# A change to a kernel

A Trainium2 kernel in Tile. Each change is traced through the code before it is run; then its result is given, and at the end why.

## The inputs

From the reference program:

~~~python
kernel_name = 'mk_adj_preln_d4_adj_256_f066d0'
~~~

The reference program's inputs, by name, type and shape:

~~~text
x: float32 [128, 64, 256]
adj: float32 [64, 64]
L0_gnn_Wg0: float32 [256, 256]
L0_gnn_bg0: float32 [256]
L0_gnn_Wg1: float32 [256, 256]
L0_gnn_bg1: float32 [256]
L0_gnn_Wih: float32 [4, 1024, 256]
L0_gnn_Whh: float32 [4, 1024, 256]
L0_gnn_bih: float32 [4, 1024]
L0_gnn_bhh: float32 [4, 1024]
L1_gnn_W1: float32 [512, 256]
L1_gnn_b1: float32 [512]
L1_gnn_g1: float32 [512]
L1_gnn_be1: float32 [512]
L1_gnn_W2: float32 [256, 512]
L1_gnn_b2: float32 [256]
L1_gnn_g2: float32 [256]
L1_gnn_be2: float32 [256]
L2_gnn_W: float32 [3, 256, 256]
L2_gnn_bias: float32 [256]
L3_gnn_Wqkv: float32 [256, 768]
L3_gnn_Wo: float32 [256, 256]
~~~

## The kernel

This version passes the check below. Parts that the changes do not touch are left out, as marked.

~~~python
from contextlib import ExitStack
import concourse.bass as bass
import concourse.tile as tile
from concourse import mybir
from concourse.bass import ts
from concourse.masks import make_identity
from concourse._compat import with_exitstack
F32 = mybir.dt.float32
AF = mybir.ActivationFunctionType
ALU = mybir.AluOpType
AX = mybir.AxisListType
P = 128
# ... lines 13 to 15 left out
def kernel_body(ctx: ExitStack, tc: tile.TileContext, a: dict, out: bass.AP):
# ... lines 17 to 21 left out
    SUP = 512
# ... lines 23 to 38 left out
    const = ctx.enter_context(tc.tile_pool(name="const", bufs=1))
# ... lines 40 to 52 left out
    def new_banks(**n):
        for scope, _ in reversed(list(banks.values())):
            scope.close()
        banks.clear()
        for name, bufs in n.items():
            scope = ExitStack()
            banks[name] = scope, scope.enter_context(tc.tile_pool(
                name=name, bufs=bufs, space=bass.MemoryType.PSUM, reuse_waits="tile"))
    def bank(pool="psum"):
        return banks[pool][1].tile([P, 512], F32, tag="ps", name="ps")
    new_banks(psum=8)
# ... lines 64 to 119 left out
    def row_sums():
        nc.vector.reduce_sum(rs_col, adj_bd, axis=AX.X)
        nc.vector.tensor_scalar_mul(rsb, con["bg0"], rs_col)
        ps = bank()
# ... lines 124 to 155 left out
    def normalize(dd):
        ps = bank()
        nc.tensor.matmul(ps[:, :P], ones, dd, start=True, stop=True)
        nc.vector.scalar_tensor_tensor(ahT, ahT, deg[:, 3:4], ps[:, :P], op0=ALU.mult, op1=ALU.mult)
    def bcast_q(t):
        return t[:, None, :].to_broadcast([P, Q, t.shape[1]])
    def norm_of(pool, src):
# ... lines 163 to 170 left out
        nc.vector.scalar_tensor_tensor(rn[:, 1, :], mv[:, :, 0], -1.0, rn[:, 0, :],
                                       op0=ALU.mult, op1=ALU.mult)
        return rn
    def normalize_relu(h, src, rn):
        for q in range(Q):
            nc.scalar.activation(h[:, q, :], src[:, q, :], AF.Relu,
                                 bias=rn[:, 1, q : q + 1], scale=rn[:, 0, q : q + 1])
# ... lines 178 to 182 left out
    def aggregate(pool, h, mT, tag, bufs=None):
        g = pool.tile([P, KC, SUP], F32, tag=tag, name=tag, bufs=bufs)
        for c in range(KC):
            p_ = bank()
# ... lines 187 to 190 left out
    def to_token_major(src, add, dst):
        for q2 in range(0, Q, 2):
            p_ = bank().rearrange("p (q d) -> p q d", q=2)
# ... lines 194 to 196 left out
            nc.vector.tensor_add(dst[:, q2 : q2 + 2, :], add[:, q2 : q2 + 2, :], p_)
# ... lines 198 to 254 left out
    ROUND, HALF = 10.0, SUP // 2
    with tc.tile_pool(name="pa", bufs=2) as pa, tc.tile_pool(name="pax", bufs=3) as pax:
        events, wih0, made = [], [], []
        def graph_part(s):
            t0, v = ROUND * s, {}
            def at(t, fn, *args):
                events.append((t0 + t, len(events), fn, args))
# ... lines 262 to 278 left out
            def shift(qs):
                nc.vector.scalar_tensor_tensor(v["rn"][:, 1, qs], v["mv"][:, qs, 0], -1.0,
                                               v["rn"][:, 0, qs], op0=ALU.mult, op1=ALU.mult)
            def relu(q):
                nc.scalar.activation(v["h"][:, q, :], v["xt"][:, q, :], AF.Relu,
                                     bias=v["rn"][:, 1, q : q + 1], scale=v["rn"][:, 0, q : q + 1])
            def aggregate0(g, h, c):
                if c == 0:
                    v[g] = pa.tile([P, KC, SUP], F32, tag=g, name=g)
                p_ = v["p", g, c] = bank()
# ... lines 289 to 293 left out
            def weigh(k):
                p_ = v["W", k] = bank().rearrange("p (q d) -> p q d", q=2)
# ... lines 296 to 307 left out
            def g_(c, n):
                return v["g1"][:, c, ts(n, HALF)]
            def sums(k):
                if k == 0:
                    v["t"] = pa.tile([P, 4, HALF], F32, tag="t", name="t")
# ... lines 313 to 315 left out
            def product(name, j):
                new = ("q", name) not in v
                if new:
                    v["q", name] = bank()[:, :HALF]
# ... lines 320 to 322 left out
            def begun(o, n, name):
                if name == "c":
                    v["h2"] = pa.tile([P, KC, SUP], F32, tag="h2", name="h2")
                nc.vector.scalar_tensor_tensor(
                    v["h2"][:, o, ts(n, HALF)].rearrange("p (q n) -> p q n", q=2),
                    rs_row[:, None, :].to_broadcast([P, 2, P]), con["bg1"][:, o : o + 1],
                    v["q", name].rearrange("p (q n) -> p q n", q=2), op0=ALU.mult, op1=ALU.add)
            def add(o, n, name):
                h2 = v["h2"][:, o, ts(n, HALF)]
                nc.vector.tensor_add(h2, h2, v["q", name])
            def direct(o):
                p_ = bank()
# ... lines 335 to 339 left out
                nc.vector.scalar_tensor_tensor(
                    v["h2"][:, o, :].rearrange("p (q n) -> p q n", q=Q), bcast_q(rs_row),
                    con["bg1"][:, o : o + 1], p_.rearrange("p (q n) -> p q n", q=Q),
                    op0=ALU.mult, op1=ALU.add)
# ... lines 344 to 392 left out
            at(late + 0.9, add, 0, 0, "a")
            at(late + 2.3, begun, 1, 1, "b")
            at(late + 2.7, begun, 0, 1, "a")
            at(late + 4.0, add, 0, 1, "b")
            at(late + 4.4, add, 1, 1, "a")
# ... lines 398 to 422 left out
        for _, _, fn, args in sorted(events, key=lambda e: e[:2]):
            fn(*args)
# ... lines 425 to 434 left out
    class First:
        def __init__(self, s, pool="psum"):
# ... lines 437 to 440 left out
        def turn(self, k):
# ... lines 442 to 444 left out
            v["T", k] = bank(self.pool).rearrange("p (q d) -> p q d", q=2)
# ... lines 446 to 473 left out
        def relu(self, q):
            v = self.v
            nc.scalar.activation(v["h"][:, q, :], v["xt"][:, q, :], AF.Relu,
                                 bias=v["rn"][:, 1, q : q + 1], scale=v["rn"][:, 0, q : q + 1])
        def agg(self, c):
# ... lines 479 to 481 left out
            v["p", c] = bank(self.pool)
# ... lines 483 to 492 left out
    def at(t, fn, *args):
        events.append((t, len(events), fn, args))
# ... lines 495 to 522 left out
    def gate(t0, st, j, l, w, gi, fn):
# ... lines 524 to 526 left out
        def product(bank_, k):
            if bank_ not in r:
                r[bank_] = bank()
            first_ = (bank_, k) in (("a", 1), ("b", 5), ("c", 2))
# ... lines 531 to 533 left out
            nc.tensor.matmul(wide(p_[:, :N]), wih[0][:, OF[k], gi, :], x_,
                             start=first_, stop=(j == 0), skip_group_check=True)
# ... lines 536 to 545 left out
        def act(n, hc, bank_=None):
            m = gi * KC + hc
            to = r["G"][:, :, hc, :N] if n is None else slot(n, hc)
            nc.scalar.activation(to, r[bank_][:, :N] if bank_ else to, fn,
                                 bias=lbias[:, l, m : m + 1])
        def add(n, hc, bank_):
# ... lines 552 to 559 left out
        at(t0 + 3.1, add, 0, 0, "c")
        at(t0 + 4, copy, nc.vector.tensor_copy, 1, 1, "b")
        at(t0 + 6, copy, nc.scalar.copy, 1, 0, "a")
        at(t0 + 10, add, 1, 1, "a")
        at(t0 + 11, act, 1, 1)
        at(t0 + 12, add, 1, 0, "b")
# ... lines 566 to 568 left out
    def both(fn, st, *tiles):
        def one(n):
            fn(*((t["G"] if isinstance(t, dict) and "G" in t else st["c"])[:, n, :, : st["N"]]
# ... lines 572 to 575 left out
    def step(t0, st, j, last, l, w, short_next):
# ... lines 577 to 582 left out
        for name, gi, fn in GATES:
            if j or name != "f":
                g[name], end[name] = gate(t, st, j, l, w, gi, fn)
# ... lines 586 to 664 left out
    def begin(s, t_load, t_turn=None, t_stats=None, t_relu=None, t_agg=None):
# ... lines 666 to 683 left out
        for when, fn in ((t_load, f.load), (t_turn, turned), (t_stats, stats), (t_relu, relus), (t_agg, aggs)):
            if when:
                at(t + when, fn)
# ... lines 687 to 695 left out
    for _, _, fn, args in sorted(events, key=lambda e: e[:2]):
        fn(*args)
    lstm.close()
    def bn_coeffs(name, co, stats, c):
# ... lines 700 to 702 left out
        scale, shift, v = (co[:, k, c : c + 1] for k in range(3))
        nc.gpsimd.tensor_add(v, mv[:, 1:2], eps)
        nc.gpsimd.tensor_tensor(v, v, mhalf[:, :1], ALU.pow)
        nc.gpsimd.tensor_mul(scale, v, prm[:, 1, c : c + 1])
        nc.gpsimd.tensor_mul(shift, mv[:, 0:1], scale)
        nc.gpsimd.tensor_sub(shift, prm[:, 2, c : c + 1], shift)
    co1 = const.tile([P, 3, HC], F32, tag="co1", name="co1")
    co2 = const.tile([P, 3, KC], F32, tag="co2", name="co2")
    spare = ctx.enter_context(tc.tile_pool(name="spare", bufs=1, reuse_waits="tile"))
    hbuf = [spare.tile([P, KC, GRP], F32, tag="hS", name="hS"), *hT]
    with tc.tile_pool(name="pz", bufs=1, reuse_waits="tile") as pz:
# ... lines 714 to 721 left out
        new_banks(gates=5, rest=3)
# ... lines 723 to 725 left out
        def at(t, fn, *args):
            events.append((t, len(events), fn, args))
        def half(i, g):
            t0, r = GATE * (2 * i + g), {}
            z = {(n, o): zslot(2 * i + n, 2 * g + o) for n in range(2) for o in range(2)}
            def product(name, j):
                new = name not in r
                if new:
                    r[name] = bank("gates")
# ... lines 735 to 740 left out
            def evict(n, o, name):
                m = 2 * g + o
                nc.scalar.activation(z[n, o], r[name], AF.Identity, bias=con["bn1"][:, 0, m : m + 1])
            def add(n, o, name):
# ... lines 745 to 756 left out
            for t, fn, n, o, name in (((2.6, evict, 0, 0, "a"), (3.3, add, 0, 0, "c"),
                                       (3.45, evict, 1, 1, "b"), (4.35, evict, 1, 0, "a"),
                                       (5.2, add, 1, 0, "b"), (6.02, add, 1, 1, "a"),
                                       (late_a + 0.9, evict, 0, 1, "a")) if end else
                                      ((2.75, evict, 0, 0, "a"), (3.5, add, 0, 0, "c"),
                                       (4.5, evict, 1, 1, "b"), (5.35, evict, 1, 0, "a"),
                                       (7.1, add, 1, 0, "b"), (7.95, add, 1, 1, "a"),
                                       (GATE + 1.9, evict, 0, 1, "a"))):
                at(t0 + t, fn, n, o, name)
# ... lines 766 to 800 left out
        def second_product(i):
# ... lines 802 to 806 left out
            def relu(n, c, shared=False):
                if shared:
                    nc.vector.tensor_scalar(z(n, c), z(n, c), co1[:, 0, c : c + 1],
                                            co1[:, 1, c : c + 1], op0=ALU.mult, op1=ALU.add)
                    nc.vector.tensor_scalar_max(z(n, c), z(n, c), 0.0)
                else:
                    nc.scalar.activation(z(n, c), z(n, c), AF.Relu, bias=co1[:, 1, c : c + 1],
                                         scale=co1[:, 0, c : c + 1])
# ... lines 815 to 833 left out
            def product(name, j, ks=(0, 1)):
                new = name not in banks
                if new:
                    banks[name] = bank("gates" if i % 2 else "rest")
# ... lines 838 to 843 left out
            def evict(to, o, name):
                nc.scalar.activation(to, banks[name], AF.Identity, bias=con["bn2"][:, 0, o : o + 1])
            def add(to, src, name):
# ... lines 847 to 851 left out
            def at(t, fn, *args):
                events.append((t0 + slot * t, len(events), fn, args))
            def at_us(t, fn, *args):
                events.append((B + t, len(events), fn, args))
            if i < 2:
# ... lines 857 to 877 left out
                at_us((20.1, 25.6)[i], evict, y(0, 0), 0, "a")
                at_us((20.85, 26.2)[i], add, y(0, 0), y(0, 0), "c")
                at_us((22.6, 26.9)[i], stats, 0, 0)
                at_us((22.1, 26.8)[i], evict, y(1, 1), 1, "b")
                at_us((22.8, 30.1)[i], lambda: evict(sum_of("T2", 0), 0, "a"))
                at(7 if i == 0 else 5, product, "a", 6)
            else:
                for k, (n, c) in enumerate(((0, 1), (0, 3), (0, 0), (0, 2), (1, 0), (1, 2), (1, 1), (1, 3))):
                    at(-4 + 0.5 * k if i == 2 else (-6.3, -5.8, -5.3, -4.4, -3.9, -3.4, -2.4, -1.9)[k],
                       relu, n, c)
                for k, engine in enumerate((nc.vector, nc.gpsimd)):
                    for name, t in (("T1", -0.7 if i == 2 else -2.8), ("T3", 0.1), ("T2", 0.6), ("T4", 1.6)):
                        at(t, sums, name, k, engine)
                for t, name, j in ((0, "c", 2), (1, "a", 1), (3, "b", 5), (5, "a", 6)):
                    at(t, product, name, j)
                at(2.2, evict, y(0, 0), 0, "a")
                at(3.1, add, y(0, 0), y(0, 0), "c")
                at(3.6, stats, 0, 0)
                at(4, evict, y(1, 1), 1, "b")
                at(6, lambda: evict(sum_of("T2", 0), 0, "a"))
            for t, name, j in ((9, "a", 7), (11, "b", 3), (13, "a", 4)):
                at(t, product, name, j)
            at(10, lambda: add(y(1, 1), y(1, 1), "a"))
            at(10.5, stats, 1, 1)
            at(12, lambda: add(y(1, 0), sum_of("T2", 0), "b"))
            at(12.5, stats, 1, 0)
            at(14.2, lambda: evict(y(0, 1), 1, "a"))
            at(15, stats, 0, 1)
            if i == NS // 2 - 1:
                for c in range(KC):
                    at((12.7, 15.1)[c], bn_coeffs, "bn2", co2, st2, c)
        def emit(until):
            now = [e for e in events if e[0] < until]
            events[:] = [e for e in events if e[0] >= until]
            for _, _, fn, args in sorted(now, key=lambda e: e[:2]):
                fn(*args)
        for i in range(NS // 2):
            second_product(i)
        emit(B + 18.0)
        front.close()
        last.close()
        late = ctx.enter_context(tc.tile_pool(name="late", bufs=1, side="right", reuse_waits="tile"))
        adj4 = load_const("adj4", parts_d, [P, 4, P], late)
        adj3, smask = adj4[:, 0:3, :], adj4[:, 3, :]
        wl2 = late.tile([P, 7, 3, P], F32, tag="wl2", name="wl2")
        for o in range(2):
            for c in range(2):
                nc.sync.dma_start(wl2[:, 2 * o + c], a["W"].rearrange(
                    "m (c p) (o n) -> o c p m n", c=2, o=2)[o, c])
        bl2 = row_bcast("bl2", a["bias"], D, late)
        wqk = late.tile([P, KC, D], F32, tag="wqk", name="wqk")
        aqk = late.tile([P, 7, P], F32, tag="aqk", name="aqk")
        wvo = late.tile([P, KC, D], F32, tag="wvo", name="wvo")
        wqkv = weight("wqkv", a["Wqkv"], late)
        wo = weight("wo", a["Wo"], late)
        for k in range(4):
            if k != 2:
                at(B + 60 + 5.16 * k, weight_sum, wl2, k)
        with tc.tile_pool(name="tp", bufs=2, reuse_waits="tile") as tp_:
            tp.append(tp_)
            emit(1e9)
        new_banks(psum=8)
        wT = late.tile([P, 3 * KC, D], F32, tag="wT", name="wT")
        for k in range(3):
            p_ = bank().rearrange("p (d c) -> p d c", d=KC)
            for d in range(KC):
                for c in range(KC):
                    nc.tensor.transpose(p_[:, d, ts(c, P)], wqkv[:, c, ts(k * KC + d, P)], ident)
            nc.scalar.copy(wT[:, k * KC : (k + 1) * KC, :], p_)
        def weight_product(left, right, to):
            p_ = bank().rearrange("p (c m) -> p c m", c=KC)
            for c in range(KC):
                for d in range(KC):
                    nc.tensor.matmul(p_[:, c, :], wT[:, left * KC + d, ts(c, P)], right[:, d, :],
                                     start=(d == 0), stop=(d == KC - 1))
            nc.scalar.copy(to, p_)
        weight_product(0, wT[:, KC : 2 * KC, :], wqk)
        def qk_weights(k):
            if k < 4:
                o, c = divmod(k, 2)
# ... lines 958 to 964 stand in the diff
            tc.tile_pool(name="pc1", bufs=1, reuse_waits="tile") as pc1:
        events = []
        def rest(s, at, only_pair, t_T, t_n, t_G, t_W, t_sums, t_Y, t_relu3, t_h, t_QH, t_S, t_soft, t_E, t_O, end):
            first_, v = s == 0, {}
            y = [yslot(s, c) for c in range(KC)]
            def two(p_):
                return p_.rearrange("p (q d) -> p q d", q=2)
            def q2s(k):
                return slice(2 * k, 2 * k + 2)
            def load():
# ... lines 975 to 986 stand in the diff
                    v["T2"] = [two(bank()) for _ in range(2)]
                for q in range(Q):
                    nc.tensor.transpose(v["T2"][q // 2][:, q % 2, ts(c, P)], y[c][:, ts(q, P)], ident)
            def turn(k):
                if k == 0:
                    v["x2"] = pc.tile([P, Q, D], F32, tag="x2", name="x2", bufs=3)
                v["T"] = two(bank())
                for q in range(2):
                    for c in range(KC):
                        nc.tensor.transpose(v["T"][:, q, ts(c, P)], y[c][:, ts(2 * k + q, P)], ident)
            def turned(k):
                nc.vector.tensor_add(v["x2"][:, q2s(k)], v["x1"][:, q2s(k)], v["T2"][k] if first_ else v["T"])
            def norm(src, tag, halves, t_rows, t_relu):
                def new():
                    v["st"] = pc.tile([P, Q, 6], F32, tag="ln_st", name="ln_st", bufs=4)
                    v["mv"] = pc.tile([P, Q, 2], F32, tag="ln_mv", name="ln_mv", bufs=4)
                    v["rn"] = pc.tile([P, 2, Q], F32, tag="ln_rn", name="ln_rn", bufs=4)
                    v[tag] = pc.tile([P, Q, D], F32, tag=tag, name=tag)
                def stats(q):
                    nc.vector.bn_stats(v["st"][:, q, :], v[src][:, q, :])
                    nc.vector.bn_aggr(v["mv"][:, q, :], v["st"][:, q, :])
                def root(qs):
                    rn, nm = v["rn"][:, 0, qs], v["rn"][:, 1, qs]
                    nc.vector.tensor_scalar_add(rn, v["mv"][:, qs, 1], EPS)
                    nc.vector.tensor_scalar_mul(nm, v["mv"][:, qs, 0], -1.0)
                    nc.gpsimd.tensor_tensor(rn, rn, mhalf[:, : qs.stop - qs.start], ALU.pow)
                    nc.gpsimd.tensor_mul(nm, nm, rn)
                def relu(q):
                    nc.scalar.activation(v[tag][:, q, :], v[src][:, q, :], AF.Relu,
                                         bias=v["rn"][:, 1, q : q + 1], scale=v["rn"][:, 0, q : q + 1])
                at(min(t_rows) - 0.01, new)
                for q in range(Q):
                    at(t_rows[q // 2] + 0.6 * (q % 2), stats, q)
                for k, qs in enumerate((q2s(0), q2s(1)) if halves else (slice(0, Q),)):
                    at(t_relu[k] - 1.5, root, qs)
                    for q in range(qs.start, qs.stop):
                        at(t_relu[k] + 0.6 * (q - qs.start), relu, q)
            def biased(q):
                nc.gpsimd.tensor_add(v["x2"][:, q, :], v["x2"][:, q, :], bl2)
            def graphs3(c, k):
                if "ag" not in v:
                    v["ag"] = pc.tile([P, KC, 3, SUP], F32, tag="ag3", name="ag3")
                half = [bank()[:, : 6 * T].rearrange("p (q k n) -> p q k n", q=2, k=3)
                        for _ in range(2)]
                for q in range(2):
                    for b in range(2):
                        r = slice(b * T, (b + 1) * T)
                        nc.tensor.matmul(half[b][:, q], v["h2"][r, 2 * k + q, ts(c, P)], adj3[r, :, r],
                                         start=True, stop=True)
                for b in range(2):
                    copy = nc.vector.tensor_copy if b else nc.scalar.copy
                    to = v["ag"][:, c, :, 2 * k * P : (2 * k + 2) * P]
                    copy(to.rearrange("p k (q n) -> p q k n", q=2)[:, :, :, b * T : (b + 1) * T], half[b])
            def g_(c, n):
                return v["ag"][:, c, :, ts(n, HALF)]
            def gsum(k):
                if k == 0:
                    v["t2"] = late.tile([P, 3 * KC, D], F32, tag="wT", name="tg")
                t1, t2 = v["t2"][:, 0:3], v["t2"][:, 3:6]
                if k == 0:
                    nc.gpsimd.tensor_sub(t1, g_(0, 1), g_(0, 0))
                elif k == 1:
                    nc.gpsimd.tensor_sub(g_(0, 1), g_(1, 1), g_(0, 1))
                elif k == 2:
                    nc.gpsimd.tensor_add(t2, g_(0, 1), g_(0, 0))
                else:
                    nc.gpsimd.tensor_sub(g_(1, 0), g_(1, 0), t2)
# ... lines 1054 to 1060 stand in the diff
                    for m in range(3):
                        nc.tensor.matmul(v["g", name][:, p_, :], x_[:, m, ts(p_, P)], wl2[:, OF[j], m, :],
                                         start=new and p_ == m == 0,
                                         stop=m == 2 and (name, j) in (("a", 4), ("b", 3), ("c", 2)),
                                         skip_group_check=True)
            def gdirect(k, q):
                if q == 0:
                    v["W"] = two(bank())
                for o in range(KC):
                    for c in range(KC):
                        for m in range(3):
                            nc.tensor.matmul(v["W"][:, q, ts(o, P)], v["ag"][:, c, m, ts(2 * k + q, P)],
                                             wl2[:, 2 * o + c, m, :], start=(c == 0 and m == 0),
                                             stop=(c == KC - 1 and m == 2))
                if q:
                    if k == 0:
                        v["x3"] = pc.tile([P, Q, D], F32, tag="x3", name="x3", bufs=4)
                    nc.vector.tensor_add(v["x3"][:, q2s(k)], v["x2"][:, q2s(k)], v["W"])
            def w_(x, o, n):
                return v[x][:, q2s(n), ts(o, P)]
            def gevict(o, n, name):
                if (o, n) == (0, 0):
                    v["x3"] = pc.tile([P, Q, D], F32, tag="x3", name="x3", bufs=4)
                nc.vector.tensor_add(w_("x3", o, n), w_("x2", o, n), v["g", name])
            def gadd(o, n, name):
                nc.vector.tensor_add(w_("x3", o, n), w_("x3", o, n), v["g", name])
            def h3(c):
                if c == 0:
                    v["h3T"] = pc.tile([P, KC, SUP], F32, tag="h3T", name="h3T")
                p_ = bank()
                for q in range(Q):
                    nc.tensor.transpose(p_[:, ts(q, P)], v["h3"][:, q, ts(c, P)], ident)
                v["h", c] = p_
            def h3_copy(c):
                nc.vector.tensor_copy(v["h3T"][:, c, :], v["h", c])
            def b_(c, n):
                return v["h3T"][:, c, ts(n, HALF)]
            def qsum(k):
                if k == 1:
                    v["t"] = sums_of.tile([P, 3, 512], F32, tag="th", name="tq").rearrange(
                        "p k (n c) -> p (k n) c", c=HALF)
                t = v["t"]
                nc.gpsimd.tensor_sub(t[:, k], *(None, (b_(0, 1), b_(0, 0)), (b_(1, 1), t[:, 1]),
                                                (b_(1, 1), b_(0, 1)), (b_(1, 0), t[:, 2]))[k])
            def c_(o, n):
                return v["qk"][:, o, ts(n, HALF)]
# ... lines 1107 to 1113 stand in the diff
                nc.tensor.matmul(v["q", name], aqk[:, OF[j], :], x_, start=new,
                                 stop=(name, j) in (("a", 4), ("b", 3), ("c", 2)), skip_group_check=True)
            def qcopy(o, n, name):
                nc.scalar.copy(c_(o, n), v["q", name])
            def qadd(o, n, name):
                nc.vector.tensor_add(c_(o, n), c_(o, n), v["q", name])
            def qdirect(o):
                if o == 0:
                    v["qk"] = late.tile([P, KC, 3 * D], F32, tag="wqkv", name="qk")[:, :, :SUP]
                p_ = bank()
                for c in range(KC):
                    nc.tensor.matmul(p_, wqk[:, c, ts(o, P)], v["h3T"][:, c, :],
                                     start=(c == 0), stop=(c == KC - 1))
                nc.scalar.copy(v["qk"][:, o, :], p_)
            def hv(q):
                if q == 0:
                    v["hw"] = pc.tile([P, Q, D], F32, tag="hw", name="hw")
                if q % 2 == 0:
                    v["H"] = two(bank())
                for c in range(KC):
                    nc.tensor.matmul(v["H"][:, q % 2, :], v["h3T"][:, c, ts(q, P)], wvo[:, c, :],
                                     start=(c == 0), stop=(c == KC - 1))
            def hv_copy(k):
                nc.scalar.copy(v["hw"][:, q2s(k)], v["H"])
            def scores():
                v["S"] = bank()
                for q in range(Q):
                    for c in range(KC):
                        nc.tensor.matmul(v["S"][:, ts(q, P)], v["qk"][:, c, ts(q, P)],
                                         v["h3T"][:, c, ts(q, P)], start=(c == 0), stop=(c == KC - 1))
            def masked():
                v["sc"] = pc1.tile([P, Q, P], F32, tag="sc", name="sc")
                nc.vector.scalar_tensor_tensor(v["sc"], v["S"].rearrange("p (q n) -> p q n", q=Q),
                                               D ** -0.5, bcast_q(smask), op0=ALU.mult, op1=ALU.add)
            def largest():
                v["mx"] = pc.tile([P, 3, Q], F32, tag="mx", name="mx")
                nc.vector.tensor_reduce(v["mx"][:, 0, :], v["sc"], AX.X, ALU.max, negate=True)
            def exps(q):
                nc.scalar.activation(v["sc"][:, q, :], v["sc"][:, q, :], AF.Exp,
                                     bias=v["mx"][:, 0, q : q + 1], accum_out=v["mx"][:, 1, q : q + 1])
            def turn_e(qs):
                if qs.start == 0:
                    v["eT"] = pc1.tile([P, SUP], F32, tag="eT", name="eT")
                v["E"] = bank()
                for q in range(qs.start, qs.stop):
                    nc.tensor.transpose(v["E"][:, ts(q, P)], v["sc"][:, q, :], ident)
            def turned_e(qs):
                c = slice(qs.start * P, qs.stop * P)
                nc.vector.tensor_copy(v["eT"][:, c], v["E"][:, c])
                nc.vector.reciprocal(v["mx"][:, 2, qs], v["mx"][:, 1, qs])
            def attend(k):
                v["O", k] = two(bank())
                for q in range(2):
                    nc.tensor.matmul(v["O", k][:, q, :], v["eT"][:, ts(2 * k + q, P)],
                                     v["hw"][:, 2 * k + q, :], start=True, stop=True)
            def attended(k):
                for q in range(2 * k, 2 * k + 2):
                    nc.vector.scalar_tensor_tensor(v["x3"][:, q, :], v["O", k][:, q % 2, :],
                                                   v["mx"][:, 2, q : q + 1], v["x3"][:, q, :],
                                                   op0=ALU.mult, op1=ALU.add)
                if end:
                    nc.sync.dma_start(out_r[s, :, q2s(k)], v["x3"][:, q2s(k)])
                elif k:
# ... lines 1177 to 1183 stand in the diff
                else:
                    at(t_T + 0.1 * k, turn, k)
                at(t_T + 0.1 * k + 0.01, turned, k)
            if first_:
                norm("x2", "h2", True, (t_T + 0.455, t_T + 1.8), (t_T + 3.2, t_T + 4.6))
# ... lines 1189 to 1195 stand in the diff
                    at(t_T + 7 + 0.7 * k, biased, k)
            else:
                for t, (name, j) in zip(t_W, (("c", 2), ("a", 1), ("b", 5), ("a", 6), ("b", 3), ("a", 7), ("a", 4))):
# ... lines 1199 to 1208 stand in the diff
            for c in range(KC):
                at(t_h + 0.04 * c, h3, c)
                at(t_h + 0.45 * (c + 1), h3_copy, c)
            if not end:
                for k in range(1, 5):
                    at(t_h + 1.1 + 0.35 * k, qsum, k)
                u = 0.43
                for k, (name, j) in ((0, ("c", 2)), (1, ("a", 1)), (4, ("b", 5)), (5, ("a", 6)),
                                     (8, ("b", 3)), (9, ("a", 7)), (13, ("a", 4))):
# ... lines 1218 to 1225 stand in the diff
                at(t_QH + 10.1 * u, qadd, 1, 1, "a")
                at(t_QH + 10.2 * u, qadd, 0, 1, "b")
                at(t_QH + 14.1 * u, qcopy, 1, 0, "a")
                at(t_QH + 16 * u, hv_copy, 1)
            else:
                for o in range(KC):
                    at(t_QH[0] + 1.7 * o, qdirect, o)
                for q in range(Q):
                    at(t_QH[1 + q], hv, q)
                for k in range(2):
                    at(t_QH[2 + 2 * k] + 0.75, hv_copy, k)
            at(t_S, scores)
            at(t_S + 2, masked)
            at(t_soft, largest)
            for q in range(Q):
                at(t_soft + (0.7 if s % 2 or only_pair == NP - 1 else 2.1) + 0.6 * q, exps, q)
            for k, qs in enumerate((q2s(0), q2s(1)) if end else (slice(0, Q),)):
                at(t_E + 0.2 * k, turn_e, qs)
                at(t_E + 0.2 * k + 0.1, turned_e, qs)
            for k in range(2):
                at(t_O + 0.86 * k, attend, k)
                at(t_O + 0.86 * k + 0.9, attended, k)
        for i in range(NP):
            t0, first_, end = PERIOD * i, i == 0, i == NP - 1
# ... lines 1250 to 1256 stand in the diff
                at(-7.6, weight_product, 2, wo, wvo)
                at(17.0, weight_sum, wl2, 2)
# ... lines 1259 to 1265 stand in the diff
        for _, _, fn, args in sorted(events, key=lambda e: e[:2]):
            fn(*args)
    new_banks()
def kernel(x, adj, L0_gnn_Wg0, L0_gnn_bg0, L0_gnn_Wg1, L0_gnn_bg1, L0_gnn_Wih, L0_gnn_Whh,
           L0_gnn_bih, L0_gnn_bhh, L1_gnn_W1, L1_gnn_b1, L1_gnn_g1, L1_gnn_be1, L1_gnn_W2,
           L1_gnn_b2, L1_gnn_g2, L1_gnn_be2, L2_gnn_W, L2_gnn_bias, L3_gnn_Wqkv, L3_gnn_Wo):
    import numpy as np
    import concourse.bacc as bacc
    from concourse.bass_utils import run_bass_kernel_spmd as run
    def cols(v):
        v = np.asarray(v)
        v = v.reshape(*v.shape[:-1], -1, P)
        return np.moveaxis(v, -1, 0)
    laid = {
        "x": x, "adj": adj, "adjT": np.asarray(adj).T,
        "Wg0": L0_gnn_Wg0, "bg0": L0_gnn_bg0, "Wg1": L0_gnn_Wg1, "bg1": cols(L0_gnn_bg1),
        "WihT": np.asarray(L0_gnn_Wih).transpose(0, 2, 1),
        "WhhT": np.asarray(L0_gnn_Whh).transpose(0, 2, 1),
        "bih": cols(L0_gnn_bih), "bhh": cols(L0_gnn_bhh),
        "W1T": np.asarray(L1_gnn_W1).T, "W2T": np.asarray(L1_gnn_W2).T,
        "bn1": cols(np.stack([L1_gnn_b1, L1_gnn_g1, L1_gnn_be1])),
        "bn2": cols(np.stack([L1_gnn_b2, L1_gnn_g2, L1_gnn_be2])),
        "W": L2_gnn_W, "bias": L2_gnn_bias, "Wqkv": L3_gnn_Wqkv, "Wo": L3_gnn_Wo,
    }
    nc = bacc.Bacc("TRN2", target_bir_lowering=False, num_devices=1)
    arrays, aps = {}, {}
    for name, v in laid.items():
        v = np.ascontiguousarray(v)
        arrays[f"in_{name}_dram"] = v
        aps[name] = nc.dram_tensor(f"in_{name}_dram", v.shape, mybir.dt.from_np(v.dtype),
                                   kind="ExternalInput").ap()
    out = nc.dram_tensor("out_dram", x.shape, F32, kind="ExternalOutput").ap()
    with tile.TileContext(nc) as tc:
        kernel_body(tc, aps, out)
    r = run(nc, [arrays], core_ids=[0])
    return r.results[0]["out_dram"]
~~~

## The check

Each version is built for the chip and then run in the instruction-level simulator with its race detector on. The run must end, and the outputs must be finite and agree with the reference within bounds. A version can fail by a data race, a semaphore race, a deadlock, NaN or inf, wrong values, a read of memory that it has not written, or a refusal by the build. The simulator fills memory that was never written with NaN and refuses most reads of bytes that still belong to an earlier tile. Tile gives a tile its slot at its first write; tiles of one tag take their slots in the order in which the code first writes them, while other ready work may be reordered; a deadlock over slots is found when the kernel is built.

## Change 1, to the kernel above

~~~diff
--- before.py
+++ after.py
@@ -958,7 +958,7 @@
                 nc.gpsimd.tensor_copy(aqk[:, 2 * o + c, :], wqk[:, c, ts(o, P)])
             else:
                 weight_sum(aqk, k - 4)
-    new_banks(abc=3, psum=5)
+    new_banks(a=2, bc=1, psum=5)
     PERIOD, HALF = 52.5, SUP // 2
     NP = NS // 2
     with tc.tile_pool(name="pc", bufs=2, reuse_waits="tile") as pc, \
@@ -975,12 +975,12 @@
                 v["x1"] = pc.tile([P, Q, D], F32, tag="x1", name="x1")
                 nc.sync.dma_start(v["x1"], x1d[s])
             def affine(c):
-                if s == 1:
-                    nc.scalar.activation(y[c], y[c], AF.Identity, bias=co2[:, 1, c : c + 1],
-                                         scale=co2[:, 0, c : c + 1])
+                if first_:
+                    nc.vector.tensor_scalar(y[c], y[c], co2[:, 0, c : c + 1], co2[:, 1, c : c + 1],
+                                            op0=ALU.mult, op1=ALU.add)
                     return
-                nc.vector.tensor_scalar(y[c], y[c], co2[:, 0, c : c + 1], co2[:, 1, c : c + 1],
-                                        op0=ALU.mult, op1=ALU.add)
+                nc.scalar.activation(y[c], y[c], AF.Identity, bias=co2[:, 1, c : c + 1],
+                                     scale=co2[:, 0, c : c + 1])
             def turn_chunk(c):
                 if c == 0:
                     v["x2"] = pc.tile([P, Q, D], F32, tag="x2", name="x2", bufs=3)
@@ -1054,7 +1054,7 @@
             def gproduct(name, j):
                 new = ("g", name) not in v
                 if new:
-                    v["g", name] = two(bank("abc")[:, :HALF])
+                    v["g", name] = two(bank("a" if name == "a" else "bc")[:, :HALF])
                 x_ = (g_(0, 0), g_(1, 0), g_(1, 1), g_(1, 0), v["t2"][:, 0:3] if j == 5 else None,
                       v["t2"][:, 3:6] if j == 6 else None, g_(0, 1))[j - 1]
                 for p_ in range(2):
@@ -1107,7 +1107,7 @@
             def qproduct(name, j):
                 new = ("q", name) not in v
                 if new:
-                    v["q", name] = bank("abc")[:, :HALF]
+                    v["q", name] = bank("a" if name == "a" else "bc")[:, :HALF]
                 if "qk" not in v:
                     v["qk"] = late.tile([P, KC, 3 * D], F32, tag="wqkv", name="qk")[:, :, :SUP]
                 x_ = (b_(0, 0), b_(1, 0), b_(1, 1), *(v["t"][:, k] for k in (4, 1, 2, 3)))[j - 1]
@@ -1177,7 +1177,7 @@
                     nc.sync.dma_start(out_r[s], v["x3"])
             at(t_T - 8, load)
             for c in range(KC):
-                at(t_T - (2 if first_ else 4.8 if s == 1 else 9 if s % 2 else 16.5) + (0.6 if s != 1 else 0.1) * c, affine, c)
+                at(t_T - (2 if first_ else 4.8 if s == 1 else 11 if s % 2 else 19) + (0.9 if s != 1 else 0.1) * c, affine, c)
             for k in range(2):
                 if first_:
                     at(t_T - (2 - k) * 0.05, turn_chunk, k)
@@ -1189,7 +1189,7 @@
             else:
                 norm("x2", "h2", False, (t_n, t_n + 1.2), (t_n + (4.1 if s == 1 else 14.7 if s % 2 else 7.5),))
             for k in range(4):
-                at(t_G + 0.8 * k, graphs3, *((k % 2, k // 2) if first_ else (k // 2, k % 2)))
+                at(t_G + (1.3 if s % 2 and s > 1 else 0.8) * k, graphs3, *((k % 2, k // 2) if first_ else (k // 2, k % 2)))
             if first_:
                 for k in range(4):
                     at(t_W[k], gdirect, k // 2, k % 2)
@@ -1199,10 +1199,9 @@
                     at(t, gproduct, name, j)
                 for q in range(Q):
                     at(t_n + (19.8 if s % 2 and s > 1 else 10.5) + 0.7 * q, biased, q)
-                for t, fn, *args in ((1, gevict, 0, 0, "a"), (2, gevict, 1, 1, "b"), (3, gevict, 0, 1, "a"),
+                for t, fn, *args in ((0, gevict, 0, 0, "c"), (1, gadd, 0, 0, "a"), (2, gevict, 1, 1, "b"), (3, gevict, 0, 1, "a"),
                                      (6, gevict, 1, 0, "a"), (4, gadd, 0, 1, "b"), (5, gadd, 1, 1, "a")):
                     at(t_W[t] + 1.35, fn, *args)
-                at(t_W[1] + 1.8, gadd, 0, 0, "c")
                 for k in range(4):
                     at(t_sums[k], gsum, k)
             norm("x3", "h3", False, t_Y, (t_relu3,))
@@ -1218,8 +1217,8 @@
                     at(t_QH + k * u, qproduct, name, j)
                 for q, k in enumerate((2, 6, 10, 14)):
                     at(t_QH + k * u, hv, q)
-                at(t_QH + 2 * u, qcopy, 0, 0, "a")
-                at(t_QH + 3 * u, qadd, 0, 0, "c")
+                at(t_QH + 1.1 * u, qcopy, 0, 0, "c")
+                at(t_QH + 3 * u, qadd, 0, 0, "a")
                 at(t_QH + 5.1 * u, qcopy, 1, 1, "b")
                 at(t_QH + 6.1 * u, qcopy, 0, 1, "a")
                 at(t_QH + 8 * u, hv_copy, 0)
@@ -1250,7 +1249,7 @@
             def at(t, fn, *args, t0=t0):
                 events.append((t0 + t, len(events), fn, args))
             rest(2 * i, at, i, -8.6 if first_ else -14.5, -12.5, 0,
-                 (7.0, 9.6, 12.2, 14.8) if first_ else (7.0, 8.3, 9.6, 10.9, 12.2, 13.5, 16.1),
+                 (7.0, 9.6, 12.2, 14.8) if first_ else (7.0, 8.3, 9.6, 10.9, 12.2, 13.5, 16.8),
                  (3.3, 5.2, 7.1, 9.0), (12.5, 17.5) if first_ else (17.9, 15.3), 21.3, 24.6, 31.4, 40.0, 42.7,
                  46.3 if end else 48.46, 50.4 if end else 50.85, False)
             if first_:
@@ -1259,7 +1258,7 @@
                 for k in range(8):
                     at(4 + 0.5 * k, qk_weights, k)
             rest(2 * i + 1, at, i, -3.0 if first_ else -43.5, 1.5 if first_ else -41.6,
-                 12.3 if first_ else 3.5, (17.85, 19.6, 20.9, 22.2, 23.5, 24.8, 29.65),
+                 12.3 if first_ else 7.9, (17.85, 19.6, 20.9, 22.2, 23.5, 24.8, 29.65),
                  (16.0, 17.0, 18.0, 22.0) if first_ else (12.3, 14.2, 16.1, 22.0), (32.0, 31.2), 35.3, 39.1,
                  (42.0, 45.4, 48.7, 49.6, 52.1) if end else 42.0, 46.7 if end else 48.9,
                  49.5 if end else 59.5, 53.0 if end else 67.35, 53.8 if end else 79.5, end)
~~~

### Trace

1. Hunks in order.
   - `new_banks(a=2, bc=1, psum=5)` replaces `abc=3`: still 8 PSUM banks, but two pools with 2 slots and 1 slot.
   - `affine`: VectorE only for s=0, ScalarE for all others.
   - `gproduct` and `qproduct`: "a" takes pool `a`; "b" and "c" share pool `bc`.
   - `affine` offsets become 11 (odd s>1) and 19 (even s>0), spacing 0.9.
   - `graphs3` spacing is 1.3 for odd s>1.
   - Evictions: "c" now starts quarter (0,0), and "a" is added to it.
   - `qcopy`/`qadd` of (0,0) swap in the same way.
   - Even s>0: `t_W[6]` goes from 16.1 to 16.8.
   - Odd s>1: `t_G` goes from 3.5 to 7.9.

2. Argument mapping, needed for every time below. The signature is `t_T, t_n, t_G, t_W, t_sums, t_Y, t_relu3, t_h, t_QH, t_S, ...`. Even s>0 therefore has t_G=0, t_W=(7.0, 8.3, 9.6, 10.9, 12.2, 13.5, 16.8), t_sums=(3.3, ..., 9.0), t_Y=(17.9, 15.3), t_relu3=21.3, t_h=24.6, t_QH=31.4. Odd s has t_W=(17.85, 19.6, 20.9, 22.2, 23.5, 24.8, 29.65), t_Y=(32.0, 31.2), and, when not `end`, t_QH=42.0. Both streams of pair i use t0=52.5·i. The code is emitted by `sorted(events, ...)`, so event time is program order.

3. Can the single `bc` slot cause a cycle?
   - Even g: "c" is written at 7.0 and last read at 8.35 by `gevict(0,0,"c")`. "b" is first written at 9.6 and last read at 12.2+1.35=13.55.
   - Odd g: "c" runs 17.85 to 19.2, "b" 20.9 to 24.85.
   - Even q: "c" runs 31.4 to 31.87, "b" 33.12 to 35.79.
   - Odd q (not `end`): "c" runs 42.0 to 42.47, "b" 43.72 to 46.39.
   - The next even g starts at 59.5.
   
   Each tenant's last reader precedes the next first write in program order, so no cycle arises here.

4. Pool `a`, two slots: even g 8.3 to 18.15, odd g 19.6 to 31.0, even q 31.83 to 37.46, odd q 42.43 to 48.06. At most one is live at once. Space: 2+1+5=8 banks, the whole of PSUM and no more.

5. Does starting (0,0) from "c" change the sum or read too early? "a" holds only product 1 until j=6 at t_W[3]=10.9; `gadd(0,0,"a")` runs at 8.3+1.35=9.65, between them. `gevict(0,0,"c")` at 8.35 also creates `v["x3"]`, before every other use. For q: `qcopy` of "c" at 31.873 follows its product at 31.4; `qadd` of "a" at 32.69 follows product 1 at 31.83 and precedes j=6 at 33.55. The sums agree with the old ones.

6. `affine` on ScalarE: the bias and scale are `[P,1]` slices of `co2`, and func is Identity with in-place fp32 `y[c]`. The Trainium skill's ScalarE page gives ACTIVATE as func(scale·in+bias) with per-partition pointers, the same affine. It now runs at t_T−19 and t_T−18.1, earlier than before, and still ahead of `turn`. For s=2 that is 52.5−14.5−19=19.0, later than the whole BN phase printed above. How `yslot` maps is left out.

7. Odd `graphs3`: t_G=7.9 plus 1.3k gives 7.9, 9.2, 10.5, 11.8. `gsum(0)` at 12.3 reads both halves of chunk 0, finished by 9.2. The tag `h2` now stays live to 11.8; the next odd h2 gets its first write by `relu` at 52.5−41.6+14.7=25.6, and the even one at 47.5. Two slots suffice.

8. The last constant, 16.8. Who depends on it? The list entry `(6, gevict, 1, 0, "a")` is issued at `t_W[6] + 1.35`, now 18.15 (it was 17.45). It performs the only write of quarter (1,0): `w_("x3", 1, 0)` is `v["x3"][:, 0:2, 128:256]`, the second column half of q=0 and q=1.

9. Who reads that quarter first? `norm("x3", "h3", False, t_Y, (t_relu3,))` issues `at(t_rows[q // 2] + 0.6 * (q % 2), stats, q)`. With t_Y=(17.9, 15.3): q=0 at 17.9, q=1 at 18.5, q=2 at 15.3, q=3 at 15.9. `stats(0)` does `bn_stats(v["st"][:, 0, :], v["x3"][:, 0, :])`, all 256 columns.

10. Question: is 17.9 before 18.15 in program order? Both carry the same t0, and the sort key is time first. For i=1, s=2: `stats(0)` is emitted at 70.4 and `gevict(1,0,"a")` at 70.65. Old code: 69.95 before 70.4. Now the read comes first. Tile derives its dependencies from that order, so the late write waits for the read as a WAR hazard instead of feeding it.

11. Does anything else fill those columns? `gevict(0,0,"c")` and `gadd(0,0,"a")` cover columns 0:128 of q 0 and 1; (1,1) and (0,1) cover q 2 and 3. `gdirect` writes `x3` only for s=0. No line writes x3[:, 0, 128:256] of this tile earlier. `x3` has `bufs=4`; s=0 and s=1 took two tiles, so s=2 gets a fresh region of `pc`: memory of an earlier tile or never written.

12. Other quarters: (1,1) last at 13.5+1.35=14.85 and (0,1) at 13.55, before 15.3. Odd s: 29.65+1.35=31.0, before 31.2. For s=0, `gdirect(0,1)` at 9.6 precedes 12.5. Only q=0 of even s>0 is broken; q=1 at 18.5 follows 18.15.

13. Weighing: the bank split and swapped evictions close. The move of `t_W[6]` puts the bn_stats read ahead of the only write of half its row, for every even s from 2 on. That is fixed by program order, so it holds on every schedule. The read meets bytes this tile never wrote; NaN or wrong statistics would only follow after it. Forecast: the run fails at a read of unwritten or foreign memory.

Verdict before the run: it reads memory that it has not written, or goes out of bounds (chance of passing: 4 in 100).

### Result

The version read memory that it had not written, or went out of bounds.

~~~text
RuntimeError: Attempt to read data for sbuf tensor x3_7747 (id: 738) accessed memory that's potentially conflicting with
  - z13_5631 (line 719, id: 566)
~~~

## Trying a fix

Step 10 found it, with steps 9 and 11: `x3_7747` is the tile whose row `stats(0)` reads too early. Its unwritten quarter still belongs to `z13_5631`, allocated at line 719; 738 and 566 are the two tensors' ids. Moving `t_Y` keeps 16.8.

~~~diff
--- before.py
+++ after.py
@@ -1251,5 +1251,5 @@
             rest(2 * i, at, i, -8.6 if first_ else -14.5, -12.5, 0,
                  (7.0, 9.6, 12.2, 14.8) if first_ else (7.0, 8.3, 9.6, 10.9, 12.2, 13.5, 16.8),
-                 (3.3, 5.2, 7.1, 9.0), (12.5, 17.5) if first_ else (17.9, 15.3), 21.3, 24.6, 31.4, 40.0, 42.7,
+                 (3.3, 5.2, 7.1, 9.0), (12.5, 17.5) if first_ else (18.4, 15.3), 21.3, 24.6, 31.4, 40.0, 42.7,
                  46.3 if end else 48.46, 50.4 if end else 50.85, False)
             if first_:
~~~

`stats` for q=0 and q=1 moves to 18.4 and 19.0, after the write at 18.15 and before `root` at 19.8. `new` stays at 15.29, because 15.3 is still the smaller row time, and no tile's first write moves. Banks stay at eight. The remaining risk is a fault hidden by the first one, perhaps in the bank split or the moved `affine`; the printed orders there close, so a pass is likely. Chance of passing: 90 in 100.

The patched version passed the check.

The pass confirms that ordering the read after the late write cures the fault; the patched version was not run on a chip. It adds no dependency beyond the one needed, although it also moves `stats(1)`, which already came after the write. It keeps every line of the change, giving up part of the gap before `root`: 0.8 from `stats(1)` instead of 1.3. Returning `t_W[6]` to 16.1 would also restore the order, at the cost of that line. No hunk was tested alone.

## Why change 1 failed

The rule comes from the code: events run through `sorted(events, ...)`, so event time is program order, and Tile builds its dependencies from that order. Before the change, 17.45 preceding 17.9 protected the read.

A chip would be harmed (not run): the mean and variance for `h3` of q=0 would come in part from stale bytes, since half of the columns read were not yet written.

The trace in hindsight. The forecast was right, and by the true cause. Steps 8 to 10 decided it: the late eviction, the unmoved row time and program order by event time.

One wording is false: steps 8 and 13 call `gevict(1, 0, "a")` the only write of that quarter, but `attended(0)` also writes `v["x3"][:, q, :]` for q 0 and 1, at `t_O + 0.9`: 51.75, or 51.3 in the last pair. It comes after the read, so the forecast stands.

Step 11 left two cases open, never written or an earlier tile; the message settles it as an earlier tile. The patched version keeps the `a`/`bc` pools, the swapped "c" evictions, the ScalarE `affine` and the later `graphs3`, so the doubts of steps 3 to 7 close under this check. Step 6 left `yslot` open because its mapping is left out. The trace named no second fault, and the patched version showed none.

To carry over. When a schedule constant that times a write is moved in a kernel whose program order is a sort by time, recompute, for each read that covers the written sub-block, the last write that the read needs, and see that it still comes first, including for reads whose own constant did not move.
